# A change to a kernel

A Trainium2 kernel in Tile. Each change is traced through the code before it is run; then its result is given, and at the end why.

## The inputs

From the reference program:

~~~python
kernel_name = 'mk_gnn_resnorm_d1_gnn_r8_98109c'
_drawn_inputs = setup_inputs
def setup_inputs(seed: int=0):
    np.random.seed(seed)
    _w = jnp.asarray
    def _rec_inputs():
        import jax
        import jax.numpy as jnp
        _gk = jax.random.key(seed)
        x = -8.776e-05 + 1 * jax.random.normal(jax.random.fold_in(_gk, 1), (12500, 128), jnp.float32)
        src = jax.random.randint(jax.random.fold_in(_gk, 2), (400000,), 0, 12500, jnp.int32)
        dst = jnp.minimum((12500 * jax.random.uniform(jax.random.fold_in(_gk, 3), (400000,)) ** 2.0).astype(jnp.int32), 99999)
        _o = jnp.argsort(dst, stable=True)
        src = src[_o]
        dst = dst[_o]
        edge_weight = jax.random.uniform(jax.random.fold_in(_gk, 12), (400000,), jnp.float32, 0.0, 12)
        return (x, src, dst, edge_weight)
    x, src, dst, edge_weight = _rec_inputs()
    def _L0_gnn_setup():
        import jax, jax.numpy as jnp
        import numpy as np
        import math
        N_ATOMS = 5000
        HIDDEN = 128
        NUM_RBF = 50
        CUTOFF = 10.0
        N_EDGES = 80000
        key = jax.random.key(seed)
        ks = jax.random.split(key, 12)
        s = lambda fan_in: 1.0 / np.sqrt(fan_in)
        inp = {'h': jax.random.normal(ks[0], (N_ATOMS, HIDDEN), dtype=jnp.float32), 'edge_index': jax.random.randint(ks[1], (2, N_EDGES), 0, N_ATOMS, dtype=jnp.int64), 'distances': jax.random.uniform(ks[2], (N_EDGES,), dtype=jnp.float32) * 12.0, 'fw1': jax.random.uniform(ks[3], (NUM_RBF, HIDDEN), jnp.float32, -s(NUM_RBF), s(NUM_RBF)), 'fb1': jnp.zeros((HIDDEN,), jnp.float32), 'fw2': jax.random.uniform(ks[4], (HIDDEN, HIDDEN), jnp.float32, -s(HIDDEN), s(HIDDEN)), 'fb2': jnp.zeros((HIDDEN,), jnp.float32), 'pw': jax.random.uniform(ks[5], (HIDDEN, HIDDEN), jnp.float32, -s(HIDDEN), s(HIDDEN)), 'pb': jnp.zeros((HIDDEN,), jnp.float32), 'mw1': jax.random.uniform(ks[6], (HIDDEN, HIDDEN), jnp.float32, -s(HIDDEN), s(HIDDEN)), 'mb1': jnp.zeros((HIDDEN,), jnp.float32), 'mw2': jax.random.uniform(ks[7], (HIDDEN, HIDDEN), jnp.float32, -s(HIDDEN), s(HIDDEN)), 'mb2': jnp.zeros((HIDDEN,), jnp.float32)}
        return inp
    _L0_gnn_all = _L0_gnn_setup()
    _L0_gnn_in = {k: v for k, v in _L0_gnn_all.items() if k in ('fw1', 'fb1', 'fw2', 'fb2', 'pw', 'pb', 'mw1', 'mb1', 'mw2', 'mb2')}
    del _L0_gnn_all
    return {'x': x, 'src': src, 'dst': dst, 'edge_weight': edge_weight, 'L0_gnn_fw1': _L0_gnn_in['fw1'], 'L0_gnn_fb1': _L0_gnn_in['fb1'], 'L0_gnn_fw2': _L0_gnn_in['fw2'], 'L0_gnn_fb2': _L0_gnn_in['fb2'], 'L0_gnn_pw': _L0_gnn_in['pw'], 'L0_gnn_pb': _L0_gnn_in['pb'], 'L0_gnn_mw1': _L0_gnn_in['mw1'], 'L0_gnn_mb1': _L0_gnn_in['mb1'], 'L0_gnn_mw2': _L0_gnn_in['mw2'], 'L0_gnn_mb2': _L0_gnn_in['mb2']}
def setup_inputs(seed=0):
    import zlib
    import numpy as np
    out = dict(_drawn_inputs(seed))
    spreads = {'L0_gnn_fb1': (0.0, 0.8),
     'L0_gnn_fb2': (0.0, 0.346),
     'L0_gnn_pb': (0.0, 0.432),
     'L0_gnn_mb1': (0.0, 0.512),
     'L0_gnn_mb2': (0.0, 0.1)}
    factors = {'edge_weight': 4.688, 'L0_gnn_fw1': 8.0, 'L0_gnn_fw2': 7.36, 'L0_gnn_pw': 3.245}
    for name, (base, spread) in spreads.items():
        noise = np.random.default_rng([zlib.crc32(name.encode()), seed]).standard_normal(out[name].shape)
        drawn = base * np.exp(spread * noise) if base else spread * noise
        out[name] = jnp.asarray(drawn.astype(out[name].dtype))
    for name, factor in factors.items():
        out[name] = (out[name] * factor).astype(out[name].dtype)
    return out
~~~

## The kernel

This version passes the check below.

~~~python
import math
from contextlib import ExitStack
import concourse.bass as bass
import concourse.tile as tile
from concourse import mybir
from concourse.bass import ds
from concourse.masks import make_identity
from concourse._compat import with_exitstack
F32 = mybir.dt.float32
BF16 = mybir.dt.bfloat16
I32 = mybir.dt.int32
AF = mybir.ActivationFunctionType
OP = mybir.AluOpType
AX = mybir.AxisListType
PSUM = bass.MemoryType.PSUM
DRAM = bass.MemoryType.DRAM
P = 128
CUTOFF = 10.0
NUM_RBF = 50
KR = NUM_RBF + 1
LN_EPS = 1e-5
W = 128
QT = 4
QE = QT * P
WS = 500
SB = 14
RB = 8
ROWS = (180, 435, 500, 512, 512, 512, 474)
CAPS = (58, 124, 136, 136, 136, 136, 132)
QB = (0, 7, 26, 48, 70, 93, 115, 141)
NC_ = len(QB) - 1
WIDE_C = 4
NQ = QB[-1]
NL = 139
AHEAD = 3
AHEAD_X = 4
FROM_X = 8
GOT = 8
LATER = 24, 4
CLEARED = 3000
CLEAR_Q = 28
CLEAR_C = 2
PACK_US = 1.5
DONE = (0.162, 4.9)
TAIL = {84: 4, 88: 3, 91: 2, 93: 3, 96: 2}
NODES = 70
@with_exitstack
def kernel_body(
    ctx: ExitStack,
    tc: tile.TileContext,
    x: bass.AP,
    src: bass.AP,
    dst: bass.AP,
    edge_weight: bass.AP,
    fw1: bass.AP,
    fb1: bass.AP,
    fw2: bass.AP,
    fb2: bass.AP,
    pw: bass.AP,
    pb: bass.AP,
    mw1: bass.AP,
    mb1: bass.AP,
    mw2: bass.AP,
    mb2: bass.AP,
    out: bass.AP,
):
    nc = tc.nc
    N, H = x.shape
    E = src.shape[0]
    R_MAX = max(ROWS)
    NT = -(-N // P)
    NP = 2 * NQ
    MW = 2 * (NQ * QE + QE)
    CLEAR = (0, 128 * P, 384 * P, MW)
    assert H == P == W and GOT == LATER[1] + 4 and LATER[0] % GOT == 0
    assert E == P * sum(ROWS) and E % P == 0 and W <= N <= 1 << SB
    assert R_MAX < 1 << (32 - RB - SB) and MW % P == 0 and len(CAPS) == len(ROWS) == NC_
    assert all(cap <= r for cap, r in zip(CAPS, ROWS))
    width = CUTOFF / NUM_RBF * 0.5
    keep = ctx.enter_context(tc.tile_pool(name="keep", bufs=1))
    dram = ctx.enter_context(tc.tile_pool(name="dram", bufs=1, space=DRAM))
    work = ctx.enter_context(tc.tile_pool(name="work", bufs=2))
    ps = ctx.enter_context(tc.tile_pool(name="ps", bufs=2, space=PSUM))
    x_sb = {}
    def load_x(t0, n=None):
        t = work.tile([P, 4, H], F32, name="x4", bufs=8)
        node_dma(t0, t, x, False, n)
        x_sb[t0] = t
    def rows(t0, n=None):
        n = n or TAIL.get(t0, 4)
        return [min(P, N - t * P) for t in range(t0, min(t0 + n, NT))]
    def alike(r):
        full = sum(1 for m in r if m == P)
        return [v for v in ((0, full, P), (full, len(r) - full, r[-1])) if v[1]]
    def node_dma(t0, sb, dr, store, n=None):
        for a, m, k in alike(rows(t0, n)):
            d = dr[(t0 + a) * P:(t0 + a) * P + m * k].rearrange("(t p) f -> p t f", p=k)
            s = sb[:k, a:a + m]
            nc.sync.dma_start(d, s) if store else nc.sync.dma_start(s, d)
    raw = {}
    def load_rows(c):
        raw[c] = []
        for name, ap, dt in (("r_d", edge_weight, I32), ("r_dst", dst, I32), ("r_src", src, I32)):
            t = work.tile([P, R_MAX], dt, name=name, bufs=2)[:, :ROWS[c]]
            v = ap[P * sum(ROWS[:c]):P * sum(ROWS[:c + 1])].rearrange("(r l) -> r l", r=P)
            nc.sync.dma_start(t, v if ap is not edge_weight else v.bitcast(I32))
            raw[c].append(t)
    order = ctx.enter_context(tc.manual_schedule())
    ident = keep.tile([P, P], F32, name="ident")
    make_identity(nc, ident)
    iota_i = keep.tile([P, WS], I32, name="iota_i")
    nc.gpsimd.iota(iota_i, pattern=[[1, WS]], base=0, channel_multiplier=0)
    part_i = keep.tile([P, 1], I32, name="part_i")
    nc.gpsimd.iota(part_i, pattern=[[0, 1]], base=0, channel_multiplier=1)
    zero_i = keep.tile([P, 376], I32, name="zero_i")
    nc.gpsimd.memset(zero_i, 0)
    packed = dram.tile([3, MW], I32, name="packed")
    def clear_packed(k, eng):
        a, b = CLEAR[k:k + 2]
        for i in range(3):
            v = packed[i, a:b].rearrange("(p w) -> p w", p=P)
            for w0 in range(0, (b - a) // P, 376):
                n = min(376, (b - a) // P - w0)
                eng.dma_start(v[:, w0:w0 + n], zero_i[:, :n])
    clear_packed(0, nc.gpsimd)
    aggT = keep.tile([P, N], F32, name="aggT")
    to_clear = [(n0, min(n0 + WS, N)) for n0 in range(0, N, WS)]
    def clear(pieces=1, to=N):
        while pieces and to_clear and to_clear[0][0] < to:
            a, b = to_clear.pop(0)
            nc.scalar.activation(aggT[:, a:b], iota_n[:, :b - a], AF.Copy, scale=0.0)
            pieces -= 1
    def row(ap):
        return ap.rearrange("(o f) -> o f", o=1)
    def load(name, shape, ap, eng=nc.sync):
        t = keep.tile(shape, F32, name=name)
        eng.dma_start(t, ap)
        return t
    def load_bias(name, ap, eng=nc.sync):
        return load(name + "_f", [96, H], row(ap).to_broadcast([96, H]), eng)
    load_rows(0)
    pb_f = load_bias("pb", pb, nc.scalar)
    pw_sb = load("pw_sb", [H, H], pw, nc.scalar)
    for t0 in range(0, 4 * AHEAD_X, 4):
        load_x(t0, 4)
    w1_sb = keep.tile([P, H], F32, name="w1_sb")
    fb2_f, mb1_f, mb2_f = (keep.tile([96, H], F32, name=k) for k in ("fb2_f", "mb1_f", "mb2_f"))
    fw2_sb, mw1_sb, mw2_sb = (keep.tile([H, H], F32, name=k)
                              for k in ("fw2_sb", "mw1_sb", "mw2_sb"))
    loads = [(w1_sb[p0 + a:p0 + b], ap) for p0 in (0, 64)
             for a, b, ap in ((0, NUM_RBF, fw1), (NUM_RBF, KR, row(fb1)))]
    loads += [(fb2_f, row(fb2).to_broadcast([96, H])), (fw2_sb, fw2)]
    loads_later = [(mb1_f, row(mb1).to_broadcast([96, H])), (mb2_f, row(mb2).to_broadcast([96, H])),
                   (mw1_sb, mw1), (mw2_sb, mw2)]
    eps = keep.tile([P, 1], F32, name="eps")
    nc.vector.memset(eps, LN_EPS)
    half_pi = keep.tile([P, 1], F32, name="half_pi")
    nc.vector.memset(half_pi, math.pi / 2)
    warm = keep.tile([P, 1], F32, name="warm")
    nc.scalar.copy(warm, half_pi)
    ones = keep.tile([P, P], F32, name="ones")
    nc.vector.memset(ones, 1.0)
    ones_b = keep.tile([96, QE], BF16, name="ones_b")
    nc.vector.memset(ones_b, 1.0)
    bias_b = {}
    for name in ("pb", "fb2", "mb1", "mb2"):
        bias_b[name] = keep.tile([96, 4, H], BF16, name=name + "_b")
        nc.vector.memset(bias_b[name], 0.0)
    took = keep.tile([P, NC_], F32, name="took")
    nc.vector.memset(took, 0.0)
    low = keep.tile([P, NC_], F32, name="low")
    nc.vector.memset(low, 0.0)
    iota_n = keep.tile([P, WS], F32, name="iota_n")
    nc.vector.tensor_copy(iota_n, iota_i)
    part_f = keep.tile([P, 1], F32, name="part_f")
    nc.vector.tensor_copy(part_f, part_i)
    even = keep.tile([64, 64], F32, name="even")
    nc.vector.tensor_copy(even.rearrange("p (m t) -> p m t", t=2),
                          ident[:64, 0:64:2][:, :, None].to_broadcast([64, 32, 2]))
    before = keep.tile([P, P], F32, name="before")
    nc.vector.tensor_scalar(before, iota_n[:, :P], part_f, None, op0=OP.is_gt)
    third, side, end = (keep.tile([P, 1], F32, name=k) for k in ("third", "side", "end"))
    def sides():
        nc.vector.tensor_scalar(third, part_f, -1.0, 1.0 / 3, op0=OP.add, op1=OP.mult)
        for v in (1.5, -1.5):
            nc.vector.tensor_scalar(third, third, v * (1 << 23), None, op0=OP.add)
        nc.vector.scalar_tensor_tensor(side, third, -3.0, part_f, op0=OP.mult, op1=OP.add)
        nc.vector.tensor_scalar(side, side, float(MW), None, op0=OP.mult)
        nc.vector.tensor_scalar(end, part_f, 2.0, float(2 * NQ * QE), op0=OP.mult, op1=OP.add)
    k_f, rbf_scale, rbf_bias = (keep.tile([P, 1], F32, name=k)
                                for k in ("k_f", "rbf_scale", "rbf_bias"))
    def centers():
        nc.vector.tensor_scalar(k_f, part_f, 64.0, -64.0, op0=OP.is_ge, op1=OP.mult)
        nc.vector.tensor_add(k_f, k_f, part_f)
        nc.vector.tensor_scalar(rbf_scale, k_f, float(NUM_RBF), None, op0=OP.is_lt)
        nc.vector.tensor_scalar(rbf_bias, k_f, -CUTOFF / (NUM_RBF - 1), rbf_scale,
                                op0=OP.mult, op1=OP.mult)
    def part_of(name, t, k, less=True):
        p = keep.tile([96, H], BF16, name=f"{name}_p{k}")
        nc.scalar.copy(p, t)
        nc.scalar.copy(bias_b[name][32 * k:32 * k + 1],
                       p[32 * k:32 * k + 1, None, :].to_broadcast([1, 4, H]))
        if k < 2 and less:
            nc.vector.tensor_sub(t, t, p)
        return lambda: nc.vector.tensor_sub(t, t, p)
    def rows_times(to, lT, w, bias_b, r):
        for a, c, m in alike(r):
            nc.tensor.matmul(to[:m, a:a + c, :], ones_b[:, :m], bias_b[:, :c, :], start=True,
                             stop=False)
            for k in range(a, a + c):
                nc.tensor.matmul(to[:m, k, :], lT[:, k * P:k * P + m], w, start=False,
                                 stop=(k == a + c - 1))
    srci = keep.tile([P, NP, 2], I32, name="srci")
    cut = keep.tile([P, NP, 2], F32, name="cut")
    dl = keep.tile([P, NP, 2], F32, name="dl")
    base_i = keep.tile([1, NP], I32, name="base_i")
    cnt = keep.tile([P, NC_], F32, name="cnt")
    span = keep.tile([P, NC_], F32, name="span")
    run = keep.tile([P, 1], F32, name="run")
    bad_i = keep.tile([1, 3], I32, name="bad_i")
    late_f = keep.tile([P, NC_], F32, name="late_f")
    nc.vector.memset(late_f, 0.0)
    lim = keep.tile([64, NC_], F32, name="lim")
    def limits():
        for c in range(NC_):
            nc.vector.tensor_scalar(lim[:, c:c + 1], part_f[:64], float(2 * QB[c] - DONE[1]), 0.0,
                                    op0=OP.add, op1=OP.max)
        nc.vector.scalar_tensor_tensor(lim, lim, DONE[0], lim, op0=OP.mult, op1=OP.mult)
    def done_to(p):
        return int(DONE[0] * max(p - DONE[1], 0) ** 2) - 1
    proj = dram.tile([N, H], F32, name="proj")
    near_d = dram.tile([NP, 2 * P], F32, name="near_d")
    free = [ps.tile([P, 512], F32, name=f"bank{k}", bufs=1) for k in range(4)]
    held = []
    def bank():
        while not free:
            go_on(held[0])
        return free.pop(0)
    def twice_silu(ph, s, t):
        nc.scalar.activation(t, ph, AF.Tanh, scale=0.5)
        nc.vector.scalar_tensor_tensor(s, t, 1.0, ph, op0=OP.add, op1=OP.mult)
    def fold(to, d, tmp, tmp_i):
        nc.vector.tensor_scalar(tmp_i, d, 1.0 / (2 * CUTOFF), None, op0=OP.mult)
        nc.vector.scalar_tensor_tensor(to, tmp_i, -2 * CUTOFF, d, op0=OP.mult, op1=OP.add)
        nc.vector.scalar_tensor_tensor(to, to, -1.0, to, op0=OP.mult, op1=OP.max)
        nc.vector.tensor_scalar(tmp, to, -1.0, 2 * CUTOFF, op0=OP.mult, op1=OP.add)
        nc.vector.tensor_tensor(to, to, tmp, OP.min)
    def cosine(to):
        nc.scalar.activation(to, to, AF.Sin, bias=half_pi[:to.shape[0]], scale=-math.pi / CUTOFF)
    LB = RB + SB
    def one(n):
        return 0.14 + 0.00112 * n
    def two_a_cycle(n):
        return 0.13 + 0.0006 * n
    clock = [4.2]
    pool = [0.0]
    there_at = {}
    summed = {}
    awake = [0.0] * NC_
    known = [0]
    fetched = [0]
    most = [FROM_X]
    times = [0]
    def fetches(until, most):
        while fetched[0] < min(most, known[0]) and pool[0] <= until:
            q = fetched[0]
            fetch(q, table=x if q < FROM_X else None)
            pool[0] = max(pool[0], summed.get(q - (GOT if q < sum(LATER) else LATER[1]), 0.0)) + 5.15
            there_at[q] = pool[0] + 2.2
            fetched[0] += 1
    def pack(c):
        if 1 < c < NC_ - 1:
            load_rows(c + 1)
        R, CAP = ROWS[c], CAPS[c]
        bits = (R - 1).bit_length()
        def rowed(dt, name, n=R, bufs=1):
            return work.tile([P, max(n, R_MAX) if n == R else max(CAPS)], dt, name=name,
                             bufs=bufs)[:, :n]
        r_d, r_dst, r_src = raw[c]
        dma = nc.gpsimd if c == 0 else nc.sync
        first = work.tile([P, 1], F32, name="first")
        nc.vector.tensor_copy(first, r_dst[:, 0:1])
        drop = rowed(F32, "drop")
        nc.vector.tensor_scalar(drop, r_d.bitcast(F32), CUTOFF, None, op0=OP.is_gt)
        yield two_a_cycle(R) + 0.1
        gone = rowed(F32, "gone")
        nc.vector.tensor_tensor_scan(gone, drop, drop, 0.0, op0=OP.add, op1=OP.max)
        yield one(2 * R)
        nc.vector.tensor_scalar(cnt[:, c:c + 1], gone[:, R - 1:R], -1.0, float(R),
                                op0=OP.mult, op1=OP.add)
        step = rowed(I32, "step")
        nc.vector.scalar_tensor_tensor(step, drop, 0.0, gone, op0=OP.is_equal, op1=OP.mult)
        yield one(R) + 0.1
        at = bank()
        held.append(c)
        nc.tensor.matmul(at[:, 0:1], before, cnt[:, c:c + 1], start=True, stop=(c == 0))
        if c:
            nc.tensor.matmul(at[:, 0:1], ones, run, start=False, stop=True)
            nc.vector.tensor_add(run, run, cnt[:, c:c + 1])
        else:
            nc.vector.tensor_copy(run, cnt[:, 0:1])
        rel = rowed(I32, "rel")
        nc.vector.tensor_scalar(rel, r_dst, first, None, op0=OP.subtract)
        yield two_a_cycle(R)
        relc = rowed(F32, "drop")
        nc.vector.tensor_scalar(relc, rel, -127.5, None, op0=OP.add)
        yield two_a_cycle(R)
        nc.vector.tensor_reduce(span[:, c:c + 1], relc, AX.X, OP.max, apply_absolute_value=True)
        yield one(R)
        nodes = rowed(I32, "nodes", bufs=2)
        nc.vector.scalar_tensor_tensor(nodes, rel, SB, r_src, op0=OP.logical_shift_left,
                                       op1=OP.bitwise_or)
        yield one(R)
        nc.vector.scalar_tensor_tensor(nodes, step, LB, nodes, op0=OP.logical_shift_left,
                                       op1=OP.bitwise_or)
        yield one(R)
        for b in range(bits):
            if b == 2:
                at_f = work.tile([P, 1], F32, name="at_f")
                nc.vector.tensor_scalar(at_f, at[:, 0:1], 2.0, end, op0=OP.mult, op1=OP.min)
                held.remove(c)
                free.append(at)
                at_i = work.tile([P, 1], I32, name="at_i")
                nc.vector.tensor_add(at_i, at_f, side)
                yield 0.4
            k = 1 << b
            n = min(R - k, CAP + sum(1 << j for j in range(b + 1, bits)))
            go = rowed(I32, "go")
            nc.vector.tensor_scalar(go[:, :n + k], nodes[:, :n + k], 31 - LB - b, 31,
                                    op0=OP.logical_shift_left, op1=OP.arith_shift_right)
            yield two_a_cycle(n + k)
            m = go[:, k:n + k]
            if b < bits - 1:
                after = rowed(I32, "nodes", bufs=2)
                nc.vector.scalar_tensor_tensor(after[:, :n + k], go[:, :n + k], -1,
                                               nodes[:, :n + k], op0=OP.bitwise_xor,
                                               op1=OP.bitwise_and)
                yield one(n + k)
                nc.vector.copy_predicated(after[:, :n], m, nodes[:, k:n + k])
                nodes = after
            else:
                nc.vector.copy_predicated(nodes[:, :n], m, nodes[:, k:n + k])
            yield one(n)
            nc.vector.copy_predicated(r_d[:, :n], m, r_d[:, k:n + k])
            yield one(n)
        front = nodes[:, :CAP]
        to = rowed(I32, "to", CAP)
        nc.vector.tensor_scalar(to, front, SB, (1 << RB) - 1, op0=OP.logical_shift_right,
                                op1=OP.bitwise_and)
        nc.vector.tensor_scalar(to, to, first, None, op0=OP.add)
        yield 0.4
        both = rowed(I32, "both", CAP)
        nc.vector.tensor_scalar(both, front, (1 << SB) - 1, SB, op0=OP.bitwise_and,
                                op1=OP.logical_shift_left)
        nc.vector.tensor_tensor(both, both, to, OP.bitwise_or)
        yield 0.4
        there = rowed(I32, "there", CAP)
        nc.vector.tensor_scalar(there, iota_n[:, :CAP], cnt[:, c:c + 1], -1.0,
                                op0=OP.is_lt, op1=OP.mult)
        line = work.tile([P, max(CAPS), 2], I32, name="line", bufs=2)[:, :CAP]
        nc.vector.scalar_tensor_tensor(line[:, :, 0], both, 1 << 2 * SB, there,
                                       op0=OP.bitwise_or, op1=OP.bitwise_and)
        nc.vector.tensor_tensor(line[:, :, 1], r_d[:, :CAP], there, OP.bitwise_and)
        yield 0.6
        fetches(clock[0], most[0])
        pool[0] = max(pool[0], clock[0]) + 1.35
        nc.gpsimd.indirect_dma_start(
            out=packed.rearrange("s (w o) -> (s w) o", o=1),
            out_offset=bass.IndirectOffsetOnAxis(ap=at_i[:, 0:1], axis=0),
            in_=line.rearrange("p e w -> p (e w)"), in_offset=None)
        awake[c] = pool[0] + (3.5 if c == 0 else 0.0 if c == 1 else 4.0)
        if c == 0:
            centers()
            limits()
            clock[0] += 1.2
        else:
            awake[0] = 0.0
            if c > 1:
                yield 0
        p0, np_ = 2 * QB[c], 2 * (QB[c + 1] - QB[c])
        pair = work.tile([64, 3, 512], I32, name="pair", bufs=1)
        dma.dma_start(pair[:np_], packed[:, p0 * 512:(p0 + np_) * 512]
                          .rearrange("s (p w) -> p s w", w=512))
        awake[c] = max(awake[c], clock[0]) + (10.5 if c == 1 else 3.5)
        yield 0
        def paired(dt, name):
            return work.tile([64, 256], dt, name=name, bufs=1)[:np_]
        length = paired(I32, "length")
        nc.vector.tensor_tensor(pair[:np_, 0], pair[:np_, 0], pair[:np_, 1], OP.bitwise_or)
        nc.vector.tensor_tensor(length, pair[:np_, 0, 1::2], pair[:np_, 2, 1::2], OP.bitwise_or)
        dma.dma_start(near_d[p0:p0 + np_], length.bitcast(F32))
        stored.add(c)
        two = paired(I32, "two")
        nc.vector.tensor_tensor(two, pair[:np_, 0, ::2], pair[:np_, 2, ::2], OP.bitwise_or)
        part = paired(I32, "part")
        nc.vector.tensor_scalar(part, two, SB, (1 << SB) - 1, op0=OP.logical_shift_right,
                                op1=OP.bitwise_and)
        f_src = paired(F32, "f_src")
        if c == NC_ - 1:
            spread = paired(F32, "f_cut")
            nc.vector.scalar_tensor_tensor(spread, two, float(1 << 2 * SB), iota_n[:np_, :256],
                                           op0=OP.is_lt, op1=OP.mult)
            nc.vector.tensor_add(f_src, part, spread)
            nc.vector.tensor_scalar(f_src, f_src, float(N - 1), None, op0=OP.min)
        else:
            nc.vector.tensor_scalar(f_src, part, float(N - 1), None, op0=OP.min)
        yield 2.2
        def turned():
            t = bank()
            held.append(c)
            return t, t.rearrange("p (j e) -> p j e", j=2)
        def back(t):
            held.remove(c)
            free.append(t)
        def later():
            if c > 1:
                awake[c] = clock[0] + 5.0
            return 0.0 if c > 1 else 0.5
        def to_places(f, to):
            t, tp = turned()
            for j in range(2):
                nc.tensor.transpose(tp[:, j, :np_], f[:, j * P:(j + 1) * P], ident[:np_, :np_])
            yield later()
            nc.vector.tensor_copy(to[:, p0:p0 + np_, :].rearrange("p r j -> p j r"),
                                  tp[:, :, :np_])
            back(t)
        yield from to_places(f_src, srci)
        clock[0] += 1.2
        if c == 0:
            pool[0] = clock[0] + 0.4
            awake[0] = math.inf
        known[0] = QB[c + 1]
        yield 0
        part = paired(I32, "part")
        nc.vector.tensor_scalar(part, two, (1 << SB) - 1, None, op0=OP.bitwise_and)
        base = work.tile([64, 1], F32, name="base")[:np_]
        nc.vector.tensor_scalar(base, part[:, 0:1], float((CLEARED if c <= CLEAR_C else N) - W),
                                None, op0=OP.min)
        yield 0.6
        if c < WIDE_C:
            t, tp = turned()
            nc.tensor.matmul(tp[:np_, 0, 0:1], even[:np_, :np_], base, start=True, stop=True)
            yield later()
            base = work.tile([64, 1], F32, name="base")[:np_]
            nc.vector.tensor_copy(base, tp[:np_, 0, 0:1])
            back(t)
            yield 0.7
        f_dl = paired(F32, "f_dl")
        nc.vector.tensor_scalar(f_dl, part, base, None, op0=OP.subtract)
        yield from to_places(f_dl, dl)
        t, tp = turned()
        nc.tensor.matmul(tp[0:1, 0, :np_], base, ident[:np_, :np_], start=True, stop=True)
        yield later()
        nc.vector.tensor_copy(base_i[:, p0:p0 + np_], tp[0:1, 0, :np_])
        back(t)
        yield 2.2
        mark = paired(F32, "mark")
        nc.vector.tensor_scalar(mark, two, float(1 << 2 * SB), -1.0, op0=OP.is_ge, op1=OP.mult)
        nc.vector.scalar_tensor_tensor(late_f[:np_, c:c + 1], base, lim[:np_, c:c + 1],
                                       mark[:, 0:1], op0=OP.is_lt, op1=OP.mult)
        f_cut = paired(F32, "f_cut")
        nc.vector.tensor_scalar(f_cut, length.bitcast(F32), -2 * CUTOFF, 2 * CUTOFF,
                                op0=OP.max, op1=OP.min)
        nc.scalar.activation(f_cut, f_cut, AF.Sin, scale=math.pi / (2 * CUTOFF))
        nc.scalar.activation(f_cut, f_cut, AF.Square)
        nc.vector.tensor_reduce(low[:np_, c:c + 1], length.bitcast(F32), AX.X, OP.min)
        yield 1.0
        inside = paired(F32, "inside")
        nc.vector.scalar_tensor_tensor(inside, f_dl, 0.0, mark, op0=OP.is_ge, op1=OP.mult)
        yield 0.42
        nc.vector.scalar_tensor_tensor(inside, f_dl, float(W), inside, op0=OP.is_lt, op1=OP.mult,
                                       accum_out=took[:np_, c:c + 1])
        yield 0.42
        nc.vector.scalar_tensor_tensor(f_cut, f_cut, -1.0, mark, op0=OP.add, op1=OP.mult)
        yield from to_places(f_cut, cut)
        yield 1.3
    xT_of = {}
    def turn(t0, x4=None):
        r = [P] * 4 if x4 is not None else rows(t0, 4)
        n = sum(r)
        xp = bank()
        if x4 is None:
            x4 = x_sb.pop(t0)
        for k, m in enumerate(r):
            nc.tensor.transpose(xp[:, k * P:k * P + m], x4[:m, k, :], ident[:m, :m])
        xT = work.tile([P, 4 * P], F32, name="xT", bufs=3)
        nc.scalar.copy(xT[:, :n], xp[:, :n])
        free.append(xp)
        xT_of[t0] = xT
    def project(t0):
        r = rows(t0, 4)
        b = bank()
        h = b.rearrange("p (k f) -> p k f", k=4)
        rows_times(h, xT_of.pop(t0), pw_sb, bias_b["pb"], r)
        hp = work.tile([P, 4, H], F32, name="hp", bufs=3)
        for a, c, m in alike(r):
            nc.scalar.copy(hp[:m, a:a + c], h[:m, a:a + c])
        free.append(b)
        node_dma(t0, hp, proj, True, 4)
    def multiply(q):
        turn("got", got_of[q])
        b = bank()
        h = b.rearrange("p (k f) -> p k f", k=4)
        rows_times(h, xT_of.pop("got"), pw_sb, bias_b["pb"], [P] * 4)
        nc.scalar.copy(got_of[q], h)
        free.append(b)
    d_of, rbf_of, ph_of, t_of, s_of, pu_of, got_of, pa_of, hot_of = ({} for _ in range(9))
    quad_sb = [keep.tile([P, QT, H], F32, name=f"quad{k}") for k in range(GOT)]
    def own(q, name, also):
        k = q % (4 if q >= LATER[0] + GOT else 2)
        if k > 1:
            return quad_sb[LATER[1] + 2 * also + k - 2]
        if (name, k) not in own_sb:
            own_sb[name, k] = keep.tile([P, QT, H], F32, name=f"{name}{k}")
        return own_sb[name, k]
    own_sb = {}
    def fetch(q, idx=None, table=None):
        q_at = q if q >= 0 else NQ
        got = quad_sb[q % (GOT if q_at < LATER[0] else LATER[1])]
        for j in range(QT):
            i = srci[:, 2 * q + j // 2, j % 2:j % 2 + 1] if idx is None else idx[:, j:j + 1]
            nc.gpsimd.indirect_dma_start(
                out=got[:, j, :], out_offset=None, in_=proj if table is None else table,
                in_offset=bass.IndirectOffsetOnAxis(ap=i, axis=0))
        got_of[q] = got
    def quads(o):
        return [q for q in (2 * o, 2 * o + 1) if q < NL]
    def radial(o, lengths, eng=None):
        d = work.tile([P, QE], F32, name="d", bufs=3)
        for h, ap in enumerate(lengths):
            (eng or nc.sync).dma_start(d[h * 64:h * 64 + 64], ap.to_broadcast([64, QE]))
        d_of[o] = d, len(lengths)
    next_o = [0]
    def radials(to):
        while next_o[0] < min(to, -(-NL // 2)):
            o = next_o[0]
            if not all(chunk_of(q) in stored for q in quads(o)):
                break
            radial(o, [near_d[2 * q:2 * q + 2].rearrange("(o p) e -> o (p e)", o=1)
                       for q in quads(o)])
            next_o[0] += 1
    def chunk_of(q):
        return max(c for c in range(NC_) if QB[c] <= q)
    def basis(o):
        if o not in d_of:
            for q in quads(o):
                while chunk_of(q) not in stored:
                    go_on(todo[0])
            radials(o + 1)
        d, n = d_of.pop(o)
        u = n * 64
        rbf = work.tile([P, QE], F32, name="rbf")
        nc.scalar.activation(rbf[:u], d[:u], AF.Square, bias=rbf_bias[:u], scale=rbf_scale[:u])
        nc.scalar.activation(rbf[:u], rbf[:u], AF.Exp, scale=-1.0 / (2.0 * width * width))
        rbf_of[o] = rbf, n
    def first(o):
        rbf, n = rbf_of.pop(o)
        ph = ps.tile([P, 2, QE], F32, name="ph", bufs=1)
        for h in range(n):
            p0 = h * 64
            nc.tensor.matmul(ph[:, h, :], w1_sb[p0:p0 + KR], rbf[p0:p0 + KR], start=True, stop=True)
        ph_of[o] = ph, n
    def silu(o):
        ph, n = ph_of.pop(o)
        s = work.tile([P, 2, QE], F32, name="s", bufs=3)
        nc.scalar.activation(s[:, :n], ph[:, :n], AF.Silu)
        for h in range(n):
            s_of[2 * o + h] = s[:, h]
    def second(q):
        s = s_of.pop(q)
        pu = bank()
        nc.tensor.matmul(pu, ones_b[:, :P], bias_b["fb2"].rearrange("k j f -> k (j f)"), start=True,
                         stop=False)
        for j in range(QT):
            nc.tensor.matmul(pu[:, j * H:(j + 1) * H], s[:, j * P:(j + 1) * P], fw2_sb,
                             start=False, stop=(j == QT - 1))
        pu_of[q] = pu
    def message(q, js=(0, QT)):
        msg = own(q, "msg", 0)
        a, b = js
        nc.vector.tensor_mul(msg[:, a:b, :], pu_of[q].rearrange("p (j f) -> p j f", j=QT)[:, a:b, :],
                             got_of[q][:, a:b, :])
        if b == QT:
            free.append(pu_of.pop(q))
            got_of.pop(q)
        return msg
    def place(q):
        hot = own(q, "hot", 1)
        for j in range(QT):
            at = 2 * q + j // 2, slice(j % 2, j % 2 + 1)
            nc.vector.tensor_scalar(hot[:, j, :], iota_n[:, :W], dl[:, at[0], at[1]],
                                    cut[:, at[0], at[1]], op0=OP.is_equal, op1=OP.mult)
        hot_of[q] = hot
    def windows(q):
        return 1 if chunk_of(q) < WIDE_C else 2
    def sum_up(q, msg, js=range(QT)):
        hot = hot_of[q]
        if q % 2 == 0 and 0 in js:
            pa_of["two"] = ps.tile([P, 2, 2 * W], F32, name="sums", bufs=2)
        pa = pa_of[q] = pa_of["two"][:, q % 2, :]
        n = QT // windows(q)
        for j in js:
            k = j // n
            nc.tensor.matmul(pa[:, k * W:(k + 1) * W], msg[:, j, :], hot[:, j, :],
                             start=(j % n == 0), stop=(j % n == n - 1))
    bases = {}
    def base_of(q, ks=(0, 1)):
        for k in ks:
            if k == windows(q):
                break
            _, v = nc.values_load_multi_w_load_instructions(
                base_i[0:1, 2 * q + k:2 * q + k + 1], engines=[mybir.EngineType.DVE],
                min_val=0, max_val=N - W,
                skip_runtime_bounds_check_because="bases are destinations, and at most N - W")
            bases[q, k] = v[0]
    def added(q):
        return max((q - 2) // 2 * 2 if q < NL - 14 else q - 1 if q < NL - 4 else q, 0)
    def add(q, ks=(0, 1)):
        pa = pa_of[q]
        for k in ks[:windows(q)]:
            to = aggT[:, ds(bases.pop((q, k)), W)]
            nc.vector.tensor_add(to, to, pa[:, k * W:(k + 1) * W])
    late = {}
    z_of, zs_of, py_of, st_of = {}, {}, {}, {}
    straight = set()
    def node_first(t0):
        n = sum(rows(t0))
        pz = bank()
        nc.tensor.matmul(pz[:, :n], bias_b["mb1"][:, 0, :], ones_b[:, :n], start=True, stop=False)
        nc.tensor.matmul(pz[:, :n], mw1_sb, aggT[:, t0 * P:t0 * P + n], start=False, stop=True)
        if t0 in straight:
            s = work.tile([P, QE], F32, name="zs", tag="hp", bufs=3)
            nc.scalar.activation(s[:, :n], pz[:, :n], AF.Silu)
            free.append(pz)
            zs_of[t0] = s
            return
        t = work.tile([P, QE], F32, name="zt", tag="xT", bufs=3)
        nc.scalar.activation(t[:, :n], pz[:, :n], AF.Tanh, scale=0.5)
        z_of[t0] = pz, t
    def node_silu(t0):
        if t0 in straight:
            return
        n = sum(rows(t0))
        pz, t = z_of.pop(t0)
        s = work.tile([P, QE], F32, name="zs", tag="hp", bufs=3)
        nc.vector.scalar_tensor_tensor(s[:, :n], t[:, :n], 1.0, pz[:, :n], op0=OP.add, op1=OP.mult)
        free.append(pz)
        zs_of[t0] = s
    def node_second(t0):
        py_of[t0] = bank()
        rows_times(py_of[t0].rearrange("p (k f) -> p k f", k=4), zs_of.pop(t0),
                   mw2_sb if t0 in straight else late["mw2"], bias_b["mb2"], rows(t0))
    def node_stats(t0, st):
        r = rows(t0)
        y, b = x_sb[t0], py_of.pop(t0)
        py = b.rearrange("p (k f) -> p k f", k=4)
        for a, c, m in alike(r):
            nc.vector.scalar_tensor_tensor(y[:m, a:a + c], y[:m, a:a + c], 2.0, py[:m, a:a + c],
                                           op0=OP.mult, op1=OP.add)
        free.append(b)
        for k, m in enumerate(r):
            nc.vector.bn_stats(st[:m, k, :], y[:m, k, :])
    def deviations(group, st):
        n = sum(len(rows(t)) for t in group)
        both = work.tile([P, 16, 2], F32, name="both_m", bufs=2)[:, :n]
        dif, v, s = (work.tile([P, 16], F32, name=k, bufs=2)[:, :n] for k in ("dif", "v", "dev"))
        nc.vector.tensor_sub(dif, st[:, :n, 1], st[:, :n, 4])
        nc.vector.tensor_add(both, st[:, :n, 1:3], st[:, :n, 4:6])
        nc.vector.scalar_tensor_tensor(dif, dif, H / 4.0, dif, op0=OP.mult, op1=OP.mult)
        nc.vector.tensor_add(v, both[:, :, 1], dif)
        nc.scalar.activation(s, v, AF.Sqrt, bias=eps, scale=1.0 / H)
        return group, both, s
    def scales(group, both, s):
        n = s.shape[1]
        r, by = (work.tile([P, 16], F32, name=k, bufs=2)[:, :n] for k in ("rs", "by"))
        nc.vector.reciprocal(r, s)
        nc.vector.scalar_tensor_tensor(by, both[:, :, 0], -0.5, r, op0=OP.mult, op1=OP.mult)
        at = 0
        for t in group:
            ready.append((t, r[:, at:], by[:, at:]))
            at += len(rows(t))
    def normalize(t0, rs, by, on=()):
        y = x_sb.pop(t0)
        for k, m in enumerate(rows(t0)):
            if k in on:
                nc.vector.tensor_scalar(y[:m, k, :], y[:m, k, :], rs[:m, k:k + 1], by[:m, k:k + 1],
                                        op0=OP.mult, op1=OP.add)
            else:
                nc.scalar.activation(y[:m, k, :], y[:m, k, :], AF.Identity, bias=by[:m, k:k + 1],
                                     scale=rs[:m, k:k + 1])
        node_dma(t0, y, out, True)
    ready = []
    def statistics():
        st = work.tile([P, 16, 6], F32, name="st")
        nc.vector.memset(st, 0.0)
        return st
    def finish(every):
        straight.update(every)
        for t0 in every:
            load_x(t0)
            st = statistics()
            node_first(t0)
            node_second(t0)
            node_stats(t0, st)
            scales(*deviations([t0], st))
            normalize(*ready.pop(0))
    begin, at_q = {}, NODES
    blocks = [*range(0, min(TAIL), 4), *TAIL]
    for t0 in range(0, min(TAIL), 4):
        while done_to(2 * added(at_q)) < min((t0 + 4) * P, N) and at_q < NL:
            at_q += 1
        begin[t0] = [at_q + k for k in ((0, 2, 3, 5) if NODES + 24 < at_q < NL - 20 else (0, 1, 2, 3))]
        at_q += 3 if at_q < NL - 12 else 2
    early = list(begin)
    assert begin[early[-1]][3] <= NL - 3
    straight.update(TAIL)
    def nodes(q):
        if deep:
            scales(*deep.pop())
        if ready:
            normalize(*ready.pop(0))
        for k, t0 in enumerate(early):
            if begin[t0][0] - 5 == q:
                load_x(t0)
            if begin[t0][3] == q:
                if k % 4 == 0:
                    st_of[0] = statistics()
                node_stats(t0, st_of[0][:, k % 4 * 4:])
                if k % 4 == 3:
                    deep.append(deviations(early[k // 4 * 4:k + 1], st_of[0]))
            if begin[t0][2] == q:
                node_second(t0)
            if begin[t0][0] == q:
                node_first(t0)
            if begin[t0][1] == q:
                node_silu(t0)
        for k, t0 in enumerate(TAIL):
            if q == NL - 8 + k:
                load_x(t0)
    st_of, deep = {}, []
    def tail(q):
        if q == NL - 5:
            node_first(84)
        if q == NL - 4:
            node_second(84)
        if q == NL - 3:
            node_stats(84, st_of[0][:, 4:])
            node_first(88)
            deep.append(deviations([80, 84], st_of[0]))
        if q == NL - 2:
            node_second(88)
            st_of[1] = statistics()
            node_stats(88, st_of[1])
            node_first(91)
    def count():
        miss = keep.tile([P, 5], F32, name="miss")
        nc.vector.tensor_reduce(miss[:, 0:1], cnt, AX.X, OP.add)
        nc.vector.tensor_copy(miss[:, 4:5], miss[:, 0:1])
        nc.vector.tensor_reduce(miss[:, 1:2], took, AX.X, OP.add)
        nc.vector.tensor_add(miss[:, 0:1], miss[:, 0:1], miss[:, 1:2])
        nc.vector.tensor_reduce(miss[:, 1:2], span, AX.X, OP.max)
        nc.vector.tensor_scalar(miss[:, 1:2], miss[:, 1:2], 127.5, None, op0=OP.is_gt)
        nc.vector.tensor_reduce(miss[:, 2:3], late_f, AX.X, OP.min)
        nc.vector.tensor_scalar(miss[:, 2:3], miss[:, 2:3], 0.0, None, op0=OP.is_lt)
        nc.vector.tensor_reduce(miss[:, 3:4], low, AX.X, OP.min)
        nc.vector.tensor_scalar(miss[:, 3:4], miss[:, 3:4], -2 * CUTOFF, None, op0=OP.is_lt)
        cp = bank()
        nc.tensor.matmul(cp[:1, :5], ones[:, 0:1], miss[:, :5], start=True, stop=True)
        nc.vector.tensor_reduce(miss[0:1, 0:1], cp[:1, :4], AX.X, OP.add)
        nc.vector.tensor_scalar(miss[0:1, 1:2], cp[:1, 4:5], float(-NL * QE), 0.0,
                                op0=OP.add, op1=OP.max)
        nc.vector.tensor_add(miss[0:1, 2:3], miss[0:1, 0:1], miss[0:1, 1:2])
        free.append(cp)
        nc.vector.tensor_copy(bad_i, miss[0:1, 0:3])
    stored = set()
    chunks = [pack(c) for c in range(NC_)]
    todo = list(range(NC_))
    tiles = list(range(0, NT, 4))
    def go_on(c):
        v = next(chunks[c], None)
        if v is None:
            todo.remove(c)
        else:
            clock[0] += v
    def pack_until(us, among=2):
        while clock[0] < us and todo and todo[0] < among:
            have = [c for c in todo[:2] if c < among]
            c = next((c for c in have if awake[c] <= clock[0]), None)
            if c is None:
                clock[0] = min([us] + [awake[c] for c in have])
            else:
                go_on(c)
    def multiplies(to):
        while times[0] < min(FROM_X, to):
            multiply(times[0])
            times[0] += 1
    go_on(0)
    part_of("pb", pb_f, 0)
    go_on(0)
    sides()
    clock[0] += 1.0
    part_of("pb", pb_f, 1)
    clock[0] += 0.6
    load_rows(1)
    go_on(0)
    turn(tiles[0])
    part_of("pb", pb_f, 2)
    turn(tiles[1])
    tensor = 8.0
    def ahead(k):
        if k < 2:
            basis(k)
        if k > 1:
            first(k - 2)
            silu(k - 2)
    for k, t0 in enumerate(tiles):
        if k + AHEAD_X < len(tiles):
            load_x(tiles[k + AHEAD_X], 4)
        if loads and k >= 4 and k % 2 == 0:
            nc.sync.dma_start(*loads.pop(0))
        if k == 12:
            clear_packed(1, nc.sync)
        if k in (16, 19, 22):
            if k > 16:
                take_off()
                clock[0] += 0.3
            take_off = part_of("fb2", fb2_f, (k - 16) // 3, False)
        if k == 17:
            load_rows(2)
            awake[2] = tensor + 10.0
        project(t0)
        clear(1, CLEARED)
        if k + 2 < len(tiles):
            turn(tiles[k + 2])
        tensor += 2.25
        among = 2 if k < 17 else 3
        pack_until(tensor, among)
        fetches(tensor, FROM_X)
        while times[0] < min(fetched[0], 4) and there_at[times[0]] <= tensor:
            multiply(times[0])
            times[0] += 1
            tensor += 2.1
            pack_until(tensor, among)
            fetches(tensor, FROM_X)
        if k in (17, 20, 23):
            radials((k - 14) // 3)
        if k >= len(tiles) - 4:
            ahead(k - len(tiles) + 4)
    while known[0] < QB[2]:
        go_on(todo[0])
    assert not loads
    fetches(clock[0], FROM_X)
    for q in (0, 1):
        second(q)
    basis(2)
    basis(3)
    place(0)
    def octs(q):
        return q // 4 * 2 + 2 + q % 4
    some, counted = None, []
    for q in range(NL - 1):
        while todo and todo[0] <= chunk_of(min(q + 3, NQ - 1)):
            go_on(todo[0])
        nodes(q)
        most[0] = min(NL, max(min(q + GOT, sum(LATER)), q + LATER[1]))
        fetches(clock[0], most[0])
        fetches(math.inf, min(NL, q + AHEAD + 1))
        assert fetched[0] > min(NL - 1, q + AHEAD)
        multiplies(q + 2)
        if q >= CLEAR_Q:
            clear()
        if loads_later and q >= 8:
            nc.sync.dma_start(*loads_later.pop(0))
        radials(q // 2 + 5)
        msg = message(q)
        if q + 2 < NL:
            second(q + 2)
        if q % 4 < 2 and 2 * octs(q) < NL:
            first(octs(q))
            silu(octs(q))
        if q % 4 == 3:
            for o in (q // 4 * 2 + 4, q // 4 * 2 + 5):
                if 2 * o < NL:
                    basis(o)
        sum_up(q, msg)
        now = range(added(q), added(q + 1))
        for k in now:
            base_of(k, (0,))
        place(q + 1)
        for k in now:
            base_of(k, (1,))
            add(k)
        tail(q)
        clock[0] = max(clock[0], there_at[q])
        summed[q] = clock[0] + 0.7
        clock[0] += 2.2 + 0.3 * (windows(q) - 1)
        if q == 0:
            clear_packed(2, nc.sync)
        if todo:
            pack_until(max(there_at[q + 1], clock[0] + PACK_US), NC_)
        if NODES - 8 <= q < NODES - 2:
            part_of(*(("mb1", mb1_f) if q < NODES - 5 else ("mb2", mb2_f)), (q - NODES + 8) % 3)
        elif q == NODES - 2:
            late["mw2"] = mw2_h = keep.tile([H, H], F32, name="mw2_h")
            nc.vector.tensor_scalar(mw2_h, mw2_sb, 0.5, None, op0=OP.mult)
        if not todo and not counted:
            counted.append(q)
            count()
        elif counted and some is None:
            some = nc.values_load(bad_i[0:1, 2:3], min_val=0, max_val=3 * E)
    q = NL - 1
    nodes(q)
    base_of(q)
    for j in range(QT - 1):
        sum_up(q, message(q, (j, j + 1)), (j,))
    add(q, (0,))
    node_second(91)
    sum_up(q, message(q, (QT - 1, QT)), (QT - 1,))
    add(q, (1,))
    node_stats(91, st_of[1][:, 3:])
    early_dev = deviations([88, 91], st_of[1])
    for t0 in (93, 96):
        node_first(t0)
    for t0 in (93, 96):
        node_second(t0)
    st = statistics()
    node_stats(93, st)
    scales(*early_dev)
    node_stats(96, st[:, 3:])
    last_dev = deviations([93, 96], st)
    while ready:
        normalize(*ready.pop(0))
    scales(*last_dev)
    normalize(*ready.pop(0), on=(0, 1))
    normalize(*ready.pop(0), on=(0,))
    def more(q):
        fetch(-2, srci[:, 2 * q:2 * q + 2, :].rearrange("p r j -> p (r j)"))
        radial(-1, [near_d[2 * q:2 * q + 2].rearrange("(o p) e -> o (p e)", o=1)])
        basis(-1)
        first(-1)
        silu(-1)
        second(-2)
        pu_of[q], got_of[q] = pu_of.pop(-2), got_of.pop(-2)
        place(q)
        msg = message(q)
        pa_of["two"] = ps.tile([P, 2, 2 * W], F32, name="sums", bufs=2)
        sum_up(q, msg)
        base_of(q)
        add(q)
    def everything():
        nc.vector.memset(aggT, 0.0)
        def again(e0, seen):
            def column(ap, dt, name):
                t = work.tile([P, QT], dt, name=name, bufs=1)
                nc.sync.dma_start(t, ap[ds(e0, QE)].rearrange("(j p) -> p j", p=P))
                return t
            idx = column(src, I32, "idx")
            loc_i = column(dst, I32, "loc_i")
            lengths = column(edge_weight, F32, "lengths")
            loc = work.tile([P, QT], F32, name="loc", bufs=1)
            nc.vector.tensor_copy(loc, loc_i)
            wgt = work.tile([P, QT], F32, name="wgt", bufs=1)
            near = work.tile([P, QT], F32, name="near", bufs=1)
            nc.vector.tensor_scalar(near, lengths, CUTOFF, 0.5, op0=OP.is_le, op1=OP.mult)
            if seen:
                nc.vector.memset(near[:, :seen], 0.0)
            fold(wgt, lengths, work.tile([P, QT], F32, name="fold_f", bufs=1),
                 work.tile([P, QT], I32, name="fold_i", bufs=1))
            cosine(wgt)
            nc.vector.scalar_tensor_tensor(wgt, wgt, 1.0, near, op0=OP.add, op1=OP.mult)
            fetch(-2, idx)
            radial(-1, [edge_weight[ds(e0, QE)].rearrange("(o e) -> o e", o=1)])
            basis(-1)
            first(-1)
            silu(-1)
            second(-2)
            u = own(0, "msg", 0)
            for j in range(QT):
                nc.vector.tensor_scalar(u[:, j, :], pu_of[-2][:, j * H:(j + 1) * H],
                                        wgt[:, j:j + 1], None, op0=OP.mult)
            free.append(pu_of.pop(-2))
            msg = own(1, "msg", 0)
            nc.vector.tensor_mul(msg, u, got_of.pop(-2))
            for n0 in range(0, N, WS):
                n = min(WS, N - n0)
                at = work.tile([P, QT], F32, name="at")
                nc.vector.tensor_scalar(at, loc, float(-n0), None, op0=OP.add)
                pa = bank()
                for j in range(QT):
                    hot = work.tile([P, WS], F32, name="hot_all", tag="d", bufs=3)
                    nc.vector.tensor_scalar(hot[:, :n], iota_n[:, :n], at[:, j:j + 1],
                                            None, op0=OP.is_equal)
                    nc.tensor.matmul(pa[:, :n], msg[:, j, :], hot[:, :n],
                                     start=(j == 0), stop=(j == QT - 1))
                nc.vector.tensor_add(aggT[:, n0:n0 + n], aggT[:, n0:n0 + n], pa[:, :n])
                free.append(pa)
        with tc.For_i(0, E // QE, 1) as g:
            again(g * QE, 0)
        if E % QE:
            again(E - QE, QT - E % QE // P)
        finish(blocks)
    with tc.If(some > 0):
        total = nc.values_load(bad_i[0:1, 0:1], min_val=0, max_val=2 * E)
        extra = nc.values_load(bad_i[0:1, 1:2], min_val=0, max_val=E)
        with tc.If(extra > 0):
            for q in range(NL, NQ):
                more(q)
            finish(list(TAIL))
        with tc.If(total > 0):
            everything()
_INS = ["x", "src", "dst", "edge_weight", "L0_gnn_fw1", "L0_gnn_fb1", "L0_gnn_fw2", "L0_gnn_fb2",
        "L0_gnn_pw", "L0_gnn_pb", "L0_gnn_mw1", "L0_gnn_mb1", "L0_gnn_mw2", "L0_gnn_mb2"]
def kernel(**inputs):
    import numpy as _np
    import concourse.bacc as _bacc
    import concourse.tile as _tile
    from concourse import mybir as _mybir
    from concourse.bass_utils import run_bass_kernel_spmd as _run
    nc = _bacc.Bacc("TRN2", target_bir_lowering=False, num_devices=1)
    arrays, args = {}, []
    for name in _INS:
        a = _np.ascontiguousarray(inputs[name])
        arrays[f"in_{name}_dram"] = a
        args.append(nc.dram_tensor(f"in_{name}_dram", a.shape, _mybir.dt.from_np(a.dtype), kind="ExternalInput").ap())
    shape = tuple(_np.shape(inputs["x"]))
    args.append(nc.dram_tensor("out_0_dram", shape, _mybir.dt.float32, kind="ExternalOutput").ap())
    with _tile.TileContext(nc) as tc:
        kernel_body(tc, *args)
    r = _run(nc, [arrays], core_ids=[0])
    return r.results[0]["out_0_dram"]
~~~

## The check

Each version is built for the chip and then run in the instruction-level simulator with its race detector on. The run must end, and the outputs must be finite and agree with the reference within bounds. A version can fail by a data race, a semaphore race, a deadlock, NaN or inf, wrong values, a read of memory that it has not written, or a refusal by the build. The simulator fills memory that was never written with NaN and refuses most reads of bytes that still belong to an earlier tile. Tile gives a tile its slot at its first write; tiles of one tag take their slots in the order in which the code first writes them, while other ready work may be reordered; a deadlock over slots is found when the kernel is built.

## Change 1, to the kernel above

~~~diff
--- before.py
+++ after.py
@@ -917,22 +917,23 @@
     node_second(91)
     sum_up(q, message(q, (QT - 1, QT)), (QT - 1,))
     add(q, (1,))
+    for t0 in (93, 96):
+        node_first(t0)
     node_stats(91, st_of[1][:, 3:])
     early_dev = deviations([88, 91], st_of[1])
-    for t0 in (93, 96):
-        node_first(t0)
     for t0 in (93, 96):
         node_second(t0)
     st = statistics()
     node_stats(93, st)
     scales(*early_dev)
+    normalize(*ready.pop(0))
     node_stats(96, st[:, 3:])
     last_dev = deviations([93, 96], st)
-    while ready:
-        normalize(*ready.pop(0))
     scales(*last_dev)
+    r91 = ready.pop(0)
     normalize(*ready.pop(0), on=(0, 1))
     normalize(*ready.pop(0), on=(0,))
+    normalize(*r91, on=(0,))
     def more(q):
         fetch(-2, srci[:, 2 * q:2 * q + 2, :].rearrange("p r j -> p (r j)"))
         radial(-1, [near_d[2 * q:2 * q + 2].rearrange("(o p) e -> o (p e)", o=1)])
~~~

### Trace

1. Hunks in order.
 - (a) `node_first(93)` and `node_first(96)` move ahead of `node_stats(91, ...)` and `deviations([88, 91], ...)`. They touch the bank list `free`, tag "hp" (3 slots) and reads of `aggT`.
 - (b) One `normalize(*ready.pop(0))` is added after `scales(*early_dev)`.
 - (c) `while ready: normalize(...)` is removed. After `scales(*last_dev)` one entry goes to `r91`, two more are normalized with `on=`, and `r91` comes last with `on=(0,)`. This touches the list `ready`, tiles x4, rs and by, and the rows of `out`.

2. Hunk (a), banks. Does `bank()` run dry? Entering q=138, `pu_of[138]` holds one of four banks. `node_second(91)` takes a second. The last `message` returns the first through `free.append(pu_of.pop(q))`, leaving three free. Blocks 93 and 96 are in `straight`, so each `node_first` takes one bank and appends it back after the Silu. Three stay free; `node_second(93)` and `(96)` follow after `node_stats(91)` has returned its bank. No shortage.

3. Hunk (a), slots and data. Tag "hp" holds zs of 91, 93 and 96 in three slots, and 91's reader `node_second(91)` is issued before. `aggT` columns from 93*128 on are read after `add(q, (1,))`, which still precedes. The ordering on `aggT` is therefore kept.

4. Hunk (c): what is in `ready` on arrival? The removed loop drained any number of entries, whereas the new code pops exactly four. The contents depend on `begin`, so it has to be run by hand. `done_to(p)` is int(0.162*(p-4.9)^2)-1, starting at at_q=70.
 - t0=0..48: 70, 73, 76, 79, 82, 85, 88, 91, 94, 97, 100, 103, 106; none waits (t0=44: p=200 gives 6165 >= 6144; t0=48: p=208 gives 6681 >= 6656).
 - t0=52: 109 gives p=212, 6947 < 7168, so 110. t0=56: 113 fails, so 114. t0=60: 117 fails, so 118, with offsets (0,2,3,5), stats at 123.
 - t0=64: 121 gives p=236, 8650 < 8704, so 122; next 125.
 - t0=68: 125 (p=248, 9573 >= 9216); next 128. t0=72: 128, step now 2. t0=76: 130 (p=258, 10376 >= 10240), stats at 133.
 - t0=80: 132 gives p=262, 10707 < 10752, so 133, stats at 136. The assertion `begin[early[-1]][3] <= NL - 3` holds with 136 <= 136.

5. Now `ready`, one pop per `nodes(q)`. The group 48..60 is deferred at 123 and drained at 124 to 127. The group 64..76 enters `deep` at q=133, after that call's own `deep.pop()` test.
 - 134: `scales` gives [64, 68, 72, 76]; 64 is normalized.
 - 135: 68. 136: 72; then `tail(136)` appends deviations([80, 84]).
 - 137: `scales` makes [76, 80, 84]; 76 is normalized.
 - 138 (the call after the loop): 80 is normalized.
 One entry is left: [84].

6. The new ending with that remainder. `scales(*early_dev)` makes [84, 88, 91]. The added `normalize` takes 84, not 88. `scales(*last_dev)` makes [88, 91, 93, 96]. `r91` becomes 88's entry. The two `on=` calls take 91 and 93, and the last takes 88. The entry for 96 stays in `ready`.

7. Does anything else store block 96? The store is in `normalize`: `node_dma(t0, y, out, True)`. The only later pops are in `finish`, inside `tc.If(some > 0)`; in the normal path `some` is zero. So `out` rows 12288 to 12499, 212 rows, are never written at run time. They keep the simulator's NaN fill.

8. Are the swapped `on=` arguments harmful? Block 91 has two rows of tiles and 93 has three; index k only selects the engine, and rs and by travel with their own t0. The values stay right for the blocks that are stored.

9. At build time, `finish(list(TAIL))` would pop the stale 96 first, while `x_sb[96]` still exists, so no KeyError arises; entries then lag by one. Within rs and by (2 slots), the stale 96's lagging reader is issued before the second `scales` of that `finish`. How the builder treats a tile first written outside an `If` and last used inside is not shown.

10. Weighing: bank, slot and `aggT` order close. The leftover entry is fixed by trace-time arithmetic, so the missing store of block 96 is certain on every schedule. The forecast is non-finite output in the last 212 rows, with a build complaint about the conditional code a lesser possibility.

Verdict before the run: it produces NaN or inf (chance of passing: 4 in 100).

### Result

The version deadlocked.

~~~text
DeadlockException: Deadlock detected!
Tile x4_8890 (needed by I-8023, BassTileConditionalBlock from kernel.py::1010) is waiting for a slot of tag 'x4' (without tag= or offset=, a tile's tag is its name) of pool 'work' (bufs=8); only 2 of that tag's slots are held (by x4_7507, x4_7989), but this control-flow block can't start until as many are free as its body uses.
If the tiles on a line above must be live at the same time, raise bufs= for their tag or give some of them another tag.
  line 1028, in kernel: with _tile.TileContext(nc) as tc:
~~~

## Trying a fix

The message stops at line 1010, `with tc.If(total > 0)`. That block cannot start until enough x4 slots are free, while x4_7507 and x4_7989 hold two of the eight. Step 6 found the origin: `[84, 88, 91]` is ready, but the one added `normalize` takes only 84, so 96 stays queued. `finish(list(TAIL))` then pops the old 96 first and leaves its own 96, and `everything()` pops that one inside the waiting block. The old 96 is loaded before `If(some > 0)` and popped inside it, so it keeps its slot until that `If` ends, and line 1010's block stands inside it. The two holders are likely these 96 tiles. Replacing the drain loop with counted pops set this off. A repair must leave exactly 91 before `scales(*last_dev)`. Draining at the added `normalize` keeps the new order.

~~~diff
--- before.py
+++ after.py
@@ -927,5 +927,6 @@
     node_stats(93, st)
     scales(*early_dev)
-    normalize(*ready.pop(0))
+    while len(ready) > 1:
+        normalize(*ready.pop(0))
     node_stats(96, st[:, 3:])
     last_dev = deviations([93, 96], st)
~~~

The loop stores 84 and 88, then `r91` really holds 91, and the `on=` calls take 93 and 96. `ready` and `x_sb` are empty before the conditional code, so no x4 tile crosses into line 1010. The scales of 84 are read before the last `scales` reuses their rs and by slots, and 91 keeps the other slot. Banks and the hp tag stay within their counts. A hidden ordering fault remains a small risk. Chance of passing: 94 in 100.

The patched version passed the check.

The build now completes and the simulated run ends with outputs in bounds; the patched version was not run on a chip. The patch cures the fault for the check and keeps every move of the change, hunk (a) included, which no run tested alone. The try's "A repair must leave exactly 91 before `scales(*last_dev)`" is too strong: draining to three entries just after that call would also leave 91 for `r91`.

## Why change 1 failed

The rule is the message's: the block "can't start until as many are free as its body uses". The old `while ready:` took every entry whatever its number, so the x4 tile of each entry had its last reader, the `normalize` that does `x_sb.pop(t0)`, in the same stretch of code as its load. The old 96 is loaded before `If(some > 0)` and popped only inside it, so its slot cannot be freed before that whole `If` ends, and line 1010's block lies inside it.

On a chip. The build stops while the instructions are being ordered, so no program exists and nothing reaches a chip.

The trace in hindsight. Steps 4 to 6 found the leftover 96 correctly; step 4's 9573 for p=248 should be 9572, which changes nothing. Step 9 went wrong: it saw that "`finish(list(TAIL))` would pop the stale 96 first", checked only for a KeyError and the turns of rs and by, and put the x4 tile aside as not shown. Step 10's "bank, slot and `aggT` order close" is therefore false for slots, and its ranking of a build complaint as the lesser possibility was wrong.

`t = work.tile([P, 4, H], F32, name="x4", bufs=8)` and `y = x_sb.pop(t0)` were enough to follow the slot. Step 9 also stopped at the first conditional, one short of `everything()`, whose `finish(blocks)` loads far more blocks than the tag has slots. An `If` is scheduled as one discrete unit, so a tile it must read cannot be released first.

Step 7's unwritten rows of `out` follow from the same leftover, but NaN there was never seen, since the build stopped earlier. The patched version has no leftover, so it lacks that fault too.

To carry over. When a draining loop over a build-time list becomes a fixed number of pops, count the entries on arrival, and follow any left over into later conditional blocks: a tile loaded before an outer `If` and last read inside it keeps its slot until that `If` ends, while a later block nested in it waits for the slots its body uses.
